# A change to a kernel

A Trainium2 kernel in raw Bass. Each change is traced through the code before it is run; then its result is given, and at the end why.

## The inputs

The reference program's inputs, by name, type and shape:

~~~text
x: float32 [64, 256, 256]
ctx_1024: float32 [64, 120, 256]
mask_Bx1xS2_bk0: bool [64, 1, 120]
L0_xattn_W_out: float32 [256, 256]
L0_xattn_scale: float32 []
L0_xattn_log_C: float32 []
L0_ffn_cn_w1: float32 [256, 256]
L0_ffn_cn_b1: float32 [256]
L0_ffn_cn_w2: float32 [256, 128]
L0_ffn_cn_b2: float32 [128]
L0_ffn_cn_w3: float32 [128, 64]
L0_ffn_cn_b3: float32 [64]
L0_ffn_cn_w4: float32 [64, 1]
L0_ffn_cn_b4: float32 [1]
L0_ffn_gc_w1: float32 [256, 128]
L0_ffn_gc_b1: float32 [128]
L0_ffn_gc_w2: float32 [128, 64]
L0_ffn_gc_b2: float32 [64]
L0_ffn_gc_w3: float32 [64, 1]
L0_ffn_gc_b3: float32 [1]
L0_ffn_adaptive_range: float32 [1]
~~~

## The kernel

This version passes the check below. Parts that the changes do not touch are left out, as marked.

~~~python
from contextlib import ExitStack
import concourse.bass as bass
from concourse import mybir
ALU = mybir.AluOpType
ACT = mybir.ActivationFunctionType
AX = mybir.AxisListType
F32 = mybir.dt.float32
F16 = mybir.dt.float16
U8 = mybir.dt.uint8
P = 128
EPS = 1e-5
MASKED = -1e30
# ... lines 13 to 18 left out
        self.eng, self.seen = eng, {}
# ... lines 20 to 23 left out
def xattn_ffn_kernel(nc, x, ctx, mask, W_out, scale, log_C,
                     cn_w1, cn_b1, cn_w2, cn_b2, cn_w3, cn_b3, cn_w4, cn_b4,
                     gc_w1, gc_b1, gc_w2, gc_b2, gc_w3, gc_b3, adaptive_range, out):
    NB, S, E = x.shape
    KEYS = ctx.shape[1]
    H, DH = 16, 16
    TT = S // P
    EK = E // P
# ... lines 32 to 37 left out
    GROUP = 8
    CB = 2
    CT = CB * S
    CHUNKS = GROUP // CB
    CYCLES = 3
    PASSES = CYCLES * CHUNKS
    UPDATES = (CYCLES - 1) * CHUNKS
    NORM_LAG = 3
    LAG = 4
    XR = 16
    NLOAD = 4
    BANK = 512
    NGROUPS = NB // GROUP
    with ExitStack() as stack:
        def sb(name, shape, dt=F32):
            return stack.enter_context(nc.sbuf_tensor(name, shape, dt))
# ... lines 54 to 58 left out
        wo_in = sb("wo_in", [P, EK, E])
        wo_t = sb("wo_t", [P, EK, E])
        w1 = sb("w1", [P, EK, E])
        w1_twist = sb("w1_twist", [P, EK, E])
# ... lines 63 to 79 left out
        c_tok = sb("c_tok", [P, 1])
# ... lines 81 to 85 left out
        mask_u8 = sb("mask_u8", [NB, KEYS], U8)
        mask_f = sb("mask_f", [NB, KEYS])
        exp_bias = sb("exp_bias", [KEYS, NB])
        xy = sb("xy", [P, XR, TT * E])
        cbuf = sb("cbuf", [KEYS, NLOAD, E])
# ... lines 91 to 97 left out
        neg_mean2 = sb("neg_mean2", [P, XR, TT])
        minus_half = sb("minus_half", [P, TT])
        q_hat = sb("q_hat", [P, TT, E])
# ... lines 101 to 105 left out
        k_hat = sb("k_hat", [KEYS, E])
# ... lines 107 to 112 left out
        o_tok = sb("o_tok", [P, TT, E])
# ... lines 114 to 116 left out
        rstd2 = sb("rstd2", [P, XR, TT])
        f_hat = sb("f_hat", [P, TT, E])
        f_t = sb("f_t", [P, EK, GROUP * S])
        v_t = sb("v_t", [P, EK, GROUP * S])
        f_sum = sb("f_sum", [P, EK, GROUP])
        h1 = sb("h1", [P, 2, EK, CT])
        h2 = sb("h2", [P, 2, CT])
        h3 = sb("h3", [P, 2, S])
        coup = sb("coup", [P, 2, CT])
        move_u = sb("move_u", [P, EK, CT])
        move_v = sb("move_v", [P, EK, CT])
        gh1 = sb("gh1", [P, GROUP])
# ... lines 129 to 148 stand in the diff
        SCORE_BANKS = ((0, 1), (2, 3))
        PV_BANKS = (4, 5)
        TR_BANK = 6
        X_BANK = 7
        U_BANKS, V_BANKS = (0, 1), (2, 3)
        L2_BANKS = (4, 5)
        L3_BANK = TR_BANK
        SMALL_AT = S
        TOKEN_AT = S + 32
        L4_BANK = 7
        def banks(first, n=1):
            return ps_flat[:, first * BANK:(first + n) * BANK]
# ... lines 161 to 164 left out
        s_st = [sem(f"s_st{n}") for n in range(XR)]
# ... lines 166 to 207 left out
        s_coef = sem("s_coef")
        s_tw, s_fac = sem("s_tw"), sem("s_fac")
        s_glob, s_gact, s_gcs = sem("s_glob"), sem("s_gact"), sem("s_gcs")
        s_res = sem("s_res")
        COEFS = 13
# ... lines 213 to 216 left out
        weight_loads = [
# ... lines 218 to 220 left out
            (w3[:], cn_w3),
            (w4col[0:M3, :], cn_w4), (w4col[M3:P, :], cn_w4),
            (g1[:], gc_w1.rearrange("(k p) f -> p k f", p=P)),
            (g2[:], gc_w2),
            (g3col[0:G2, :], gc_w3),
            (b1[:, 0:1], col(cn_b1[0:P])), (b1[:, 1:2], col(cn_b1[P:E])),
            (b2[:], col(cn_b2)),
            (b3[0:M3, :], col(cn_b3)), (b3[M3:P, :], col(cn_b3)),
            (gb1[:], col(gc_b1)),
            (gb2[0:G2, :], col(gc_b2)),
        ]
        for n, one in enumerate((scale, log_C, cn_b4, gc_b3, adaptive_range)):
# ... lines 233 to 245 stand in the diff
            eng.dma_start(mask_u8[:], mask.rearrange("b a k -> b (a k)")).then_inc(s_mask, 16)
            def load(b):
                if b >= XR:
                    wait(s_st[b % XR], 16 * (b // XR))
                if b >= NLOAD:
                    wait(s_stats, 2 * (b - NLOAD + 1))
                eng.dma_start(xy[:, b % XR, :], x[b].rearrange("(p t) e -> p (t e)", t=TT)) \
                   .then_inc(s_ldx[b % NLOAD], 16)
                if b >= NLOAD:
                    wait(s_khat, b - NLOAD + 1)
                    wait(s_va, b - NLOAD + 1)
                eng.dma_start(cbuf[:, b % NLOAD, :], ctx[b]).then_inc(s_ldc[b % NLOAD], 16)
            def store(b):
                wait(s_res, 4 * (b + 1))
                eng.dma_start(out[b].rearrange("(p t) e -> p (t e)", t=TT), xy[:, b % XR, :]) \
                   .then_inc(s_st[b % XR], 16)
            late = []
            for kind, i in slots():
# ... lines 264 to 272 stand in the diff
                    for dst, src in weight_loads:
                        eng.dma_start(dst, src).then_inc(s_w, 16)
                    load(2)
                elif 0 <= i + 4 < NB and i >= -1:
                    load(i + 4)
            for b in late:
                store(b)
            for n in range(XR):
                eng.wait_ge(s_st[n], 16 * (NB // XR))
        @block.gpsimd
        def _(eng):
            wait = Waits(eng)
# ... lines 285 to 296 left out
            def prepare(b):
# ... lines 298 to 301 left out
                eng.tensor_scalar(var1[:], mv1[:, b % 2, :, 1], EPS, None, ALU.add).then_inc(s_var, 1)
                wait(s_qhat, 2 * b)
                eng.tensor_scalar(neg_mean1[:], mv1[:, b % 2, :, 0], -1.0, None, ALU.mult).then_inc(s_mean, 1)
                wait(s_var, b + 1)
                eng.tensor_tensor(rstd1[:, b % 2, :], var1[:], minus_half[:], ALU.pow).then_inc(s_rstd, 1)
            def values(b):
# ... lines 308 to 310 left out
                eng.tensor_scalar(va[:, b % 3, :, 0:DH], cbuf[:, b % NLOAD, :].rearrange("k (h d) -> k h d", d=DH),
                                  1.0, None, ALU.mult).then_inc(s_va, 1)
            def query_hat(b):
# ... lines 314 to 316 left out
                for t in range(TT):
                    eng.tensor_scalar(q_hat[:, t, :], xy[:, b % XR, t * E:(t + 1) * E],
                                      neg_mean1[:, t:t + 1], rstd1[:, b % 2, t:t + 1],
                                      ALU.add, ALU.mult).then_inc(s_qhat, 1)
            def key_hat(b):
                wait(s_kinv, b + 1)
                wait(s_klo, b)
                eng.tensor_scalar(k_hat[:], cbuf[:, b % NLOAD, :], k_inv[:, 0:1], K_SCALE, ALU.mult, ALU.mult) \
                   .then_inc(s_khat, 1)
            def norm_2(b):
                wait(s_mv2, 2 * (b + 1))
                wait(s_rstd2, b)
                at = b % XR
                eng.tensor_scalar(var2[:], mv2[:, :, 1], EPS, None, ALU.add).then_inc(s_var2, 1)
                eng.tensor_scalar(neg_mean2[:, at, :], mv2[:, :, 0], -1.0, None, ALU.mult).then_inc(s_mean2, 1)
                wait(s_var2, b + 1)
                eng.tensor_tensor(rstd2[:, at, :], var2[:], minus_half[:], ALU.pow).then_inc(s_rstd2, 1)
                wait(s_rstd2, b + 1)
                wait(s_mean2, b + 1)
                wait(s_ftr, b)
                for t in range(TT):
                    eng.tensor_scalar(f_hat[:, t, :], xy[:, b % XR, t * E:(t + 1) * E],
                                      neg_mean2[:, at, t:t + 1], rstd2[:, at, t:t + 1],
                                      ALU.add, ALU.mult).then_inc(s_fhat, 1)
            def update_v(g, chunk):
                turn, number = UPDATES * g + chunk, CHUNKS * g + chunk
                tok = slice(chunk * CT, (chunk + 1) * CT)
                wait(s_uv, 2 * EK * (number + 1))
                wait(s_coup, CB * (turn + 1))
                wait(s_vupd, EK * number)
                for m in range(EK):
                    eng.tensor_tensor(move_v[:, m, :], f_t[:, m, tok], coup[:, turn % 2, :], ALU.mult) \
                       .then_inc(s_mvv, 1)
                for m in range(EK):
                    wait(s_mvv, EK * number + m + 1)
# ... lines 352 to 380 stand in the diff
                step(2, co_b2[:], c1, c2, ALU.add)
                step(3, co_a2[:], c12[:], -1.0, 1.0, ALU.mult, ALU.add, scalar=True)
                step(4, c3b2[:], c3, co_b2[:], ALU.mult)
                step(5, c3a2[:], c3, co_a2[:], ALU.mult)
                step(6, co_a3[:], co_a2[:], c3b2[:], ALU.subtract)
                step(7, co_b3[:], co_b2[:], c3a2[:], ALU.add)
                step(8, tb(a3_r), tb(co_a3), deviation, ALU.mult)
                step(9, tb(b3_r), tb(co_b3), deviation, ALU.mult)
                step(10, x_fac[:], a3_r[:], 1.0, None, ALU.add, scalar=True)
# ... lines 390 to 414 stand in the diff
                    early = i * GROUP + GROUP + LAG
                    if early + 2 < NB:
                        prepare(early + 2)
                        query_hat(early + 2)
# ... lines 419 to 439 stand in the diff
            wait(s_pool0, 8)
            eng.tensor_copy(ident16[:], ident[:]).then_inc(s_vec0, 1)
            wait(s_mask, 16)
            eng.tensor_copy(mask_f[:], mask_u8[:]).then_inc(s_vec0, 1)
            def constants():
                wait(s_w, n_weights)
                eng.memset(w4rep[:], 0.0).then_inc(s_vec0, 1)
                eng.tensor_scalar(half_b4[:], scal[:, 2:3], 0.5, None, ALU.mult).then_inc(s_vec0, 1)
                eng.tensor_scalar(half_gb3[:], scal[:, 3:4], 0.5, None, ALU.mult).then_inc(s_vec0, 1)
                eng.tensor_scalar(neg_sign[:], sign[:], -1.0, None, ALU.mult).then_inc(s_vec0, 1)
                eng.tensor_scalar(w1_twist[:, 1, :], w1[:, 0, :], sign[:, 0:1], None, ALU.mult).then_inc(s_vec0, 1)
                eng.tensor_scalar(u_scale[:], scal[:, 0:1], 1.0 / (Q_SCALE * K_SCALE * DH ** 0.5), None, ALU.mult) \
                   .then_inc(s_vec0, 1)
                eng.tensor_scalar(g3rep[0:G2, :], ones[0:G2, :], g3col[0:G2, 0:1], None, ALU.mult).then_inc(s_vec0, 1)
                wait(s_vec0, 9)
                eng.tensor_scalar(w4rep[0:M3, 0, :], ones[0:M3, :], w4col[0:M3, 0:1], None, ALU.mult).then_inc(s_vec0, 1)
                eng.tensor_scalar(w4rep[M3:P, 1, :], ones[M3:P, :], w4col[M3:P, 0:1], None, ALU.mult).then_inc(s_vec0, 1)
                eng.tensor_scalar(c_tok[:], scal[:, 4:5], 0.3, None, ALU.mult).then_inc(s_vec0, 1)
                eng.tensor_scalar(c_glob[:], scal[:, 4:5], 0.7, None, ALU.mult).then_inc(s_vec0, 1)
                eng.tensor_scalar(w1_twist[:, 0, :], w1[:, 1, :], neg_sign[:, 0:1], None, ALU.mult) \
                   .then_inc(s_vec0, 1)
                wait(s_act0, 1)
                eng.tensor_scalar(shift[:], clip[:], -EXP_ROOM, 0.0, ALU.add, ALU.max).then_inc(s_vec0, 1)
                wait(s_pe0, 2)
                eng.tensor_copy(wo_t[:].rearrange("p k e -> p (k e)"), banks(X_BANK)).then_inc(s_vec0, 1)
                wait(s_vec0, 16)
                eng.tensor_scalar(exp_bias[:], banks(TR_BANK)[0:KEYS, 0:NB], MASKED, shift[0:KEYS, 0:1],
                                  ALU.mult, ALU.subtract).then_inc(s_vec0, 1)
            def stats(b):
                wait(s_ldx[b % NLOAD], 16 * (b // NLOAD + 1))
                for t in range(TT):
                    wait(s_mv, 2 * b)
                    eng.bn_stats(stats1[:, t, :], xy[:, b % XR, t * E:(t + 1) * E]).then_inc(s_stats, 1)
# ... lines 473 to 487 left out
            def key_inverse(b):
# ... lines 489 to 493 left out
                eng.tensor_scalar(t_scale[:, b % 4, :], k_amax[:], u_scale[0:KEYS, 0:1], 1.0, ALU.mult, ALU.mult) \
                   .then_inc(s_tsc, 1)
            HEAD = 4 * 2 * DH
            def kz_heads(b, part):
                z = kz[:, b % 2, 0, part, 0, :]
                return bass.AP(z.tensor, z.offset, [list(z.ap[0]), [2 * HEAD, PAIRS], [HEAD + DH, 2], [1, DH]])
# ... lines 500 to 515 left out
            def query_high(b):
# ... lines 517 to 519 left out
                eng.tensor_scalar(q_part(b, 0), q_pairs, Q_SCALE, None, ALU.mult).then_inc(s_qhi, 1)
            def query_low(b):
                wait(s_qhi, b + 1)
                eng.scalar_tensor_tensor(q_part(b, 1), q_pairs, Q_SCALE, q_part(b, 0),
                                         ALU.mult, ALU.subtract).then_inc(s_qlo, 1)
# ... lines 525 to 528 left out
            def q_stack(b, t):
# ... lines 530 to 532 left out
                eng.tensor_copy(q_st[:, b % 2, :, t * P:(t + 1) * P],
                                banks(TR_BANK).bitcast(F16).rearrange("p (a q) -> p a q", q=P)).then_inc(s_qst, 1)
            def k_stack(b, n):
# ... lines 536 to 538 left out
                eng.tensor_copy(k_st[:, b % 2, n * PAIRS:(n + 1) * PAIRS, :],
                                banks(TR_BANK).bitcast(F16)[:, 0:PAIRS * KEYS].rearrange("p (a q) -> p a q", q=KEYS)) \
                   .then_inc(s_kst, 1)
            def divide(b):
                for t in range(TT):
                    heads = banks(PV_BANKS[t]).rearrange("p (h s) -> p h s", s=SLOT)
# ... lines 545 to 547 left out
                for t in range(TT):
                    heads = banks(PV_BANKS[t]).rearrange("p (h s) -> p h s", s=SLOT)
                    wait(s_inv, 2 * b + t + 1)
                    wait(s_oftr, b)
                    eng.tensor_tensor(o_tok[:, t, :].rearrange("p (h d) -> p h d", d=DH), heads[:, :, 0:DH],
                                      inv_sum[:, t, :].unsqueeze(2).to_broadcast([P, H, DH]), ALU.mult) \
                       .then_inc(s_otok, 1)
            def attn_features(b):
                wait(s_oftr, b + 1)
                wait(s_proj, b)
                eng.tensor_copy(of_t[:].rearrange("p k q -> p (k q)"), banks(X_BANK)).then_inc(s_oft, 1)
            def residual(b):
                wait(s_proj, b + 1)
                eng.tensor_tensor(xy[:, b % XR, :], xy[:, b % XR, :], banks(X_BANK), ALU.add).then_inc(s_y, 1)
            def stats_2(b):
                wait(s_y, b + 1)
                wait(s_mv2, 2 * b)
                for t in range(TT):
                    eng.bn_stats(stats2[:, t, :], xy[:, b % XR, t * E:(t + 1) * E]).then_inc(s_stats2, 1)
# ... lines 567 to 571 left out
            def first_layer_out(g, chunk):
                number = CHUNKS * g + chunk
                tok = slice(chunk * CT, (chunk + 1) * CT)
                if g:
                    wait(s_upd, EK * (UPDATES * (g - 1) + CHUNKS + chunk + 1))
                for m in range(EK):
                    wait(s_l1, 2 * EK * number + EK + m + 1)
                    eng.tensor_copy(v_t[:, m, tok], banks(V_BANKS[m])).then_inc(s_uv, 1)
                for m in range(EK):
                    wait(s_h1, EK * (PASSES * g + chunk) + m + 1)
                    eng.tensor_copy(f_t[:, m, tok], banks(U_BANKS[m])).then_inc(s_uv, 1)
            def couple(g, p):
                turn, chunk = UPDATES * g + p, slot_of(p)[1]
                wait(s_th, turn + 1)
                wait(s_gcs, g + 1)
                for b in range(CB):
                    c = coup[:, turn % 2, b * S:(b + 1) * S]
                    eng.tensor_scalar(c, c, c_tok[:, 0:1], c_batch[:, chunk * CB + b:chunk * CB + b + 1],
                                      ALU.mult, ALU.add).then_inc(s_coup, 1)
            def update_u(g, p):
                cyc, chunk = slot_of(p)
                turn, number = UPDATES * g + p, CHUNKS * g + chunk
                tok = slice(chunk * CT, (chunk + 1) * CT)
                wait(s_coup, CB * (turn + 1))
                if cyc == 0:
                    wait(s_uv, 2 * EK * (number + 1))
                else:
                    wait(s_vupd, EK * (number + 1))
                    wait(s_h1, EK * (PASSES * g + p + 1))
                wait(s_upd, EK * turn)
                for m in range(EK):
                    eng.tensor_tensor(move_u[:, m, :], v_t[:, m, tok], coup[:, turn % 2, :], ALU.mult) \
                       .then_inc(s_mvu, 1)
                for m in range(EK):
                    wait(s_mvu, EK * turn + m + 1)
# ... lines 607 to 614 stand in the diff
                    at = y[:, :, part * q:(part + 1) * q]
                    eng.tensor_tensor(at, at, twisted[:, b % 2, :, source * q:(source + 1) * q], op).then_inc(s_res, 1)
            def second_norm(b):
                residual(b)
                stats_2(b)
            late, early = [], None
            for kind, i in slots():
                if kind == "attention":
                    new, nxt, old, last = i + 2, i + 1, i - 2, i - NORM_LAG
                    fresh, ahead, past = new < NB and i != early, 0 <= nxt < NB, 0 <= old < NB
                    if 0 <= last < NB and i != early:
                        second_norm(last)
                    if ahead:
                        q_stack(nxt, 0)
                    if past:
                        divide(old)
                    if fresh:
                        stats(new)
                    if i == -2:
# ... lines 634 to 643 stand in the diff
                        key_inverse(new)
                    if ahead:
                        k_stack(nxt, 0)
                    if past:
                        attn_features(old)
                    if fresh:
                        query_high(new)
                        key_high(new)
                    if ahead:
                        k_stack(nxt, 1)
                    if fresh:
                        query_low(new)
# ... lines 656 to 661 stand in the diff
                    if early - NORM_LAG < NB:
# ... lines 663 to 668 stand in the diff
                        key_scale(new)
                        key_inverse(new)
# ... lines 671 to 684 stand in the diff
                            query_low(new)
                            key_low(new)
                        if new < NB and p == CHUNKS:
                            query_twice(new)
# ... lines 689 to 694 stand in the diff
            wait = Waits(eng)
            wait(s_w, n_weights)
            eng.activation(clip[:], scal[:, 1:2], ACT.Exp).then_inc(s_act0, 1)
            def tanh(b, n):
                wait(s_score, NG * b + n + 1)
                wait(s_tsc, b + 1)
                if b >= 2:
                    wait(s_pv, 2 * (b - 2) + n // 2 + 1)
                first = SCORE_BANKS[n % 2][0]
                eng.activation(probs[:, b % 2, n * HG:(n + 1) * HG, :].rearrange("k h q -> k (h q)"),
                               banks(first, 2)[0:KEYS, :], ACT.Tanh, scale=t_scale[:, b % 4, :]).then_inc(s_tanh, 1)
            def exp(b, n):
                wait(s_tanh, NG * b + 2 * n + 2)
                p = probs[:, b % 2, 2 * n * HG:2 * (n + 1) * HG, :].rearrange("k h q -> k (h q)")
                eng.activation(p, p, ACT.Exp, scale=clip[0:KEYS, 0:1], bias=exp_bias[:, b:b + 1]).then_inc(s_exp, 1)
            def attn_out(b, n):
# ... lines 711 to 713 left out
                eng.activation(o_t[:, b % 2, 2 * n:2 * n + 2, :].rearrange("p c q -> p (c q)"),
                               banks(PV_BANKS[n]), ACT.Copy).then_inc(s_ot, 1)
            def features(b):
                wait(s_ftr, b + 1)
                if b >= GROUP:
                    g, chunk = b // GROUP, b % GROUP // CB
                    wait(s_h1, EK * (PASSES * (g - 1) + (CYCLES - 1) * CHUNKS + chunk + 1))
                    wait(s_glob, 3 * g)
                at = b % GROUP
                for k in range(EK):
                    eng.activation(f_t[:, k, at * S:(at + 1) * S], banks(X_BANK)[:, k * S:(k + 1) * S],
                                   ACT.Identity, accum_out=f_sum[:, k, at:at + 1]).then_inc(s_ft, 1)
            def gelu1(g, p):
                (cyc, chunk), n = slot_of(p), PASSES * g + p
                if n >= 2:
                    wait(s_l2, n - 1)
                for m in range(EK):
                    if cyc == 0:
                        wait(s_l1, 2 * EK * (CHUNKS * g + chunk) + m + 1)
                        source = banks(U_BANKS[m])
                    else:
                        wait(s_upd, EK * (UPDATES * g + p - CHUNKS) + m + 1)
                        source = f_t[:, m, chunk * CT:(chunk + 1) * CT]
                    eng.activation(h1[:, p % 2, m, :], source, ACT.Gelu, bias=b1[:, m:m + 1]).then_inc(s_h1, 1)
            def gelu2(g, p):
                n = PASSES * g + p
                wait(s_l2, n + 1)
                if n >= 2:
                    wait(s_l3, n - 1)
                eng.activation(h2[:, p % 2, :], banks(L2_BANKS[p % 2]), ACT.Gelu, bias=b2[:, 0:1]).then_inc(s_h2, 1)
            def gelu3(g, p):
                n = PASSES * g + p
                wait(s_l3, n + 1)
                if n >= 2:
                    wait(s_ztok, n - 1)
                eng.activation(h3[:, p % 2, :], banks(L3_BANK)[:, 0:S], ACT.Gelu, bias=b3[:, 0:1]).then_inc(s_h3, 1)
            def tanh4(g, p):
                turn = UPDATES * g + p
                wait(s_l4, turn + 1)
                if turn >= 2:
                    wait(s_mvu, EK * (turn - 1))
                    before, cyc_before = (turn - 2) // UPDATES, (turn - 2) % UPDATES // CHUNKS
                    if cyc_before == 0:
                        wait(s_mvv, EK * (CHUNKS * before + (turn - 2) % UPDATES + 1))
                eng.activation(coup[:, turn % 2, :], banks(L4_BANK), ACT.Tanh, scale=0.5,
# ... lines 759 to 768 stand in the diff
                    on, past = 0 <= i < NB, 0 <= i - 1 < NB
                    if on:
                        tanh(i, 0)
                        tanh(i, 1)
                        exp(i, 0)
                    if 0 <= i - LAG < NB:
                        features(i - LAG)
                    if past:
                        attn_out(i - 1, 1)
                    if on:
                        tanh(i, 2)
                        tanh(i, 3)
                        exp(i, 1)
                        attn_out(i, 0)
                else:
                    glob = banks(TR_BANK)[:, SMALL_AT:SMALL_AT + 3 * GROUP]
                    gelu1(i, 0)
                    for p in range(PASSES + 2):
                        if p == 0:
                            wait(s_glob, 3 * i + 1)
                            eng.activation(gh1[:], glob[:, 0:GROUP], ACT.Gelu, bias=gb1[:, 0:1], scale=1.0 / S) \
                               .then_inc(s_gact, 1)
                        if 0 <= p - 2 < UPDATES:
                            tanh4(i, p - 2)
                        if p == 1:
                            wait(s_glob, 3 * i + 2)
                            eng.activation(gh2[0:G2, :], glob[0:G2, GROUP:2 * GROUP], ACT.Gelu, bias=gb2[0:G2, 0:1]) \
                               .then_inc(s_gact, 1)
                        if p == 1:
                            wait(s_glob, 3 * i + 3)
                            wait(s_gcs, i)
# ... lines 800 to 814 stand in the diff
            reader = {}
            def claim(*which):
                for bank in which:
                    for step in reader.get(bank, ()):
                        wait(*step)
            def read_by(s, n, *which):
                for bank in which:
                    reader[bank] = [(s, n)]
            wait(s_pool0, 4)
            wait(s_w, n_weights)
            for k in range(EK):
                for m in range(EK):
                    last = eng.transpose(banks(X_BANK)[:, k * E + m * P:k * E + (m + 1) * P],
# ... lines 828 to 830 left out
            eng.transpose(banks(TR_BANK)[0:KEYS, 0:NB], mask_f[:], ident[0:NB, 0:NB]).then_inc(s_pe0, 1)
            read_by(s_vec0, 17, X_BANK, TR_BANK)
            def query_stack(b, t):
                wait(s_qhl, b + 1)
                claim(TR_BANK)
                dst = banks(TR_BANK).bitcast(F16)
# ... lines 837 to 840 left out
                read_by(s_qst, 2 * b + t + 1, TR_BANK)
            def key_stack(b, n):
                wait(s_kz, b + 1)
                claim(TR_BANK)
                dst = banks(TR_BANK).bitcast(F16)
# ... lines 846 to 850 left out
                read_by(s_kst, 2 * b + n + 1, TR_BANK)
            def scores(b, n):
# ... lines 853 to 856 left out
                for j in range(HG):
                    h = n * HG + j
                    last = eng.matmul(banks(pair_of_banks[0], 2)[0:KEYS, j * S:(j + 1) * S],
# ... lines 860 to 862 left out
            def weighted_values(b, n):
# ... lines 864 to 866 left out
                for c in (2 * n, 2 * n + 1):
                    for j in range(HG):
                        h = c * HG + j
                        last = eng.matmul(banks(PV_BANKS[n])[j * SLOT:(j + 1) * SLOT, (c % 2) * S:(c % 2 + 1) * S],
# ... lines 871 to 874 left out
            def attn_to_tokens(b):
                wait(s_ot, 2 * (b + 1))
                for t in range(TT):
                    claim(PV_BANKS[t])
                    for c in range(NG):
                        last = eng.transpose(banks(PV_BANKS[t])[:, c * P:(c + 1) * P],
# ... lines 881 to 883 left out
            def attn_to_features(b):
                wait(s_otok, 2 * (b + 1))
                claim(X_BANK)
                for k in range(EK):
                    for t in range(TT):
                        last = eng.transpose(banks(X_BANK)[:, k * S + t * P:k * S + (t + 1) * P],
# ... lines 890 to 892 left out
            def project(b):
                wait(s_oft, b + 1)
                claim(X_BANK)
                for t in range(TT):
                    for k in range(EK):
                        last = eng.matmul(banks(X_BANK)[:, t * E:(t + 1) * E], of_t[:, k, t * P:(t + 1) * P],
# ... lines 899 to 901 left out
            def norm_to_features(b):
                wait(s_fhat, 2 * (b + 1))
                claim(X_BANK)
                for k in range(EK):
                    for t in range(TT):
                        last = eng.transpose(banks(X_BANK)[:, k * S + t * P:k * S + (t + 1) * P],
# ... lines 908 to 910 left out
            def layer1(g, chunk):
                wait(s_ft, 2 * (g * GROUP + (chunk + 1) * CB))
                number = CHUNKS * g + chunk
                for weights, where in ((w1, U_BANKS), (w1_twist, V_BANKS)):
                    for m in range(EK):
                        claim(where[m])
                        for k in range(EK):
                            last = eng.matmul(banks(where[m]), weights[:, k, m * P:(m + 1) * P],
                                              f_t[:, k, chunk * CT:(chunk + 1) * CT], start=(k == 0), stop=(k == EK - 1))
                        last.then_inc(s_l1, 1)
                for m in range(EK):
                    reader[V_BANKS[m]] = [(s_uv, 2 * EK * number + m + 1)]
                    reader[U_BANKS[m]] = [(s_uv, 2 * EK * number + EK + m + 1)]
            def layer2(g, p):
                n = PASSES * g + p
                bank = L2_BANKS[p % 2]
                claim(bank)
                for k in range(EK):
                    wait(s_h1, EK * n + k + 1)
                    last = eng.matmul(banks(bank), w2[:, k, :], h1[:, p % 2, k, :], start=(k == 0), stop=(k == EK - 1))
                last.then_inc(s_l2, 1)
                read_by(s_h2, n + 1, bank)
            def layer3(g, p):
                n = PASSES * g + p
# ... lines 935 to 937 left out
                for b in range(CB):
                    last = eng.matmul(banks(L3_BANK)[b * M3:(b + 1) * M3, 0:S], w3[:],
                                      h2[:, p % 2, b * S:(b + 1) * S], start=True, stop=True,
                                      tile_position=(0, b * M3))
                last.then_inc(s_l3, 1)
            def layer4(g, p):
                turn = UPDATES * g + p
                wait(s_h3, PASSES * g + p + 1)
                claim(L4_BANK)
                for b in range(CB):
                    last = eng.matmul(banks(L4_BANK)[:, b * S:(b + 1) * S], w4rep[:, b, :], h3[:, p % 2, :],
                                      start=True, stop=True)
                last.then_inc(s_l4, 1)
                read_by(s_th, turn + 1, L4_BANK)
            def token_output(g, p):
# ... lines 953 to 959 stand in the diff
            def global_net(g, layer):
                dst = banks(TR_BANK)[:, SMALL_AT:SMALL_AT + 3 * GROUP]
                if layer == 0:
                    wait(s_ft, 2 * (g + 1) * GROUP)
                    for k in range(EK):
                        last = eng.matmul(dst[:, 0:GROUP], g1[:, k, :], f_sum[:, k, :], start=(k == 0), stop=(k == EK - 1))
                else:
                    wait(s_gact, 3 * g + layer)
                    if layer == 1:
                        last = eng.matmul(dst[0:G2, GROUP:2 * GROUP], g2[:], gh1[:], start=True, stop=True)
                    else:
                        last = eng.matmul(dst[:, 2 * GROUP:3 * GROUP], g3rep[0:G2, :], gh2[0:G2, :],
                                          start=True, stop=True)
                last.then_inc(s_glob, 1)
            early = None
            for kind, i in slots():
                if kind == "attention":
                    nxt, done, old = i + 1, i - 1, i - 2
                    on, ahead, past, older = 0 <= i < NB, 0 <= nxt < NB, 0 <= done < NB, 0 <= old < NB
                    if on and i != early:
# ... lines 980 to 983 left out
                    if 0 <= i - LAG < NB:
                        norm_to_features(i - LAG)
# ... lines 986 to 989 left out
                    if past:
                        weighted_values(done, 1)
# ... lines 992 to 1002 left out
                    if older:
                        project(old)
                else:
                    early = i * GROUP + GROUP + LAG
                    claim(TR_BANK)
                    layer1(i, 0)
                    for p in range(PASSES + 2):
                        if p == 0:
                            global_net(i, 0)
                        if p == 1:
                            global_net(i, 2)
                        if p == PASSES and early < NB:
# ... lines 1015 to 1020 stand in the diff
                            layer1(i, p + 1)
                        if 0 <= p - 1 < PASSES:
                            layer3(i, p - 1)
                        if p == PASSES and early < NB:
                            scores(early, 1)
                        if p + 1 < CHUNKS and p != 1:
# ... lines 1027 to 1033 stand in the diff
        'L0_ffn_cn_w1', 'L0_ffn_cn_b1', 'L0_ffn_cn_w2', 'L0_ffn_cn_b2', 'L0_ffn_cn_w3', 'L0_ffn_cn_b3',
        'L0_ffn_cn_w4', 'L0_ffn_cn_b4', 'L0_ffn_gc_w1', 'L0_ffn_gc_b1', 'L0_ffn_gc_w2', 'L0_ffn_gc_b2',
        'L0_ffn_gc_w3', 'L0_ffn_gc_b3', 'L0_ffn_adaptive_range']
def kernel(**inputs):
    import numpy as _np
    import concourse.bacc as _bacc
    from concourse import mybir as _mybir
    from concourse.bass_utils import run_bass_kernel_spmd as _run
    nc = _bacc.Bacc("TRN2", target_bir_lowering=False, num_devices=1)
    arrays, args = {}, []
    for name in _INS:
        a = _np.ascontiguousarray(inputs[name])
        a = a.reshape(a.shape or (1,))
# ... lines 1047 to 1053 left out
~~~

## The check

Each version is built for the chip and then run in the instruction-level simulator with its race detector on. The run must end, and the outputs must be finite and agree with the reference within bounds. A version can fail by a data race, a semaphore race, a deadlock, NaN or inf, wrong values, a read of memory that it has not written, or a refusal by the build. The simulator fills memory that was never written with NaN and refuses most reads of bytes that still belong to an earlier tile. The race detector takes semaphore waits and drains, with what follows from them, as order. Queue order serves between TensorE's matmuls and transposes, except in the row-tile case below; on another engine it does not order a compute instruction's write after an earlier compute instruction's read, whatever the distance. It also counts as data races, when nothing orders them, two engines on one PSUM bank and 32-partition quadrant, reads included; two matmuls from different row tiles of one tiling mode into one bank and quadrant; and two Pool instructions in which different Q7 cores both read or both write the same 16 partitions, the cores being counted from each operand's start partition. A wait on an engine's compute instruction covers its earlier compute instructions. Most reads of SBUF or PSUM bytes last written under another tensor's name are refused, padding included.

## Change 1, to the kernel above

~~~diff
--- before.py
+++ after.py
@@ -129,20 +129,20 @@
         gh2 = sb("gh2", [P, GROUP])
         gth = sb("gth", [P, GROUP])
         c_batch = sb("c_batch", [P, GROUP])
-        PT = TT * CB
-        tok_th = sb("tok_th", [P, CHUNKS, CYCLES, PT])
-        tok_c = sb("tok_c", [P, CYCLES, PT])
-        c12 = sb("c12", [P, PT])
-        co_a2 = sb("co_a2", [P, PT])
-        co_b2 = sb("co_b2", [P, PT])
-        c3b2 = sb("c3b2", [P, PT])
-        c3a2 = sb("c3a2", [P, PT])
-        co_a3 = sb("co_a3", [P, PT])
-        co_b3 = sb("co_b3", [P, PT])
-        a3_r = sb("a3_r", [P, PT])
-        b3_r = sb("b3_r", [P, PT])
-        x_fac = sb("x_fac", [P, PT])
-        x_add = sb("x_add", [P, PT])
+        GT = TT * GROUP
+        tok_th = sb("tok_th", [P, CYCLES, GT])
+        tok_c = sb("tok_c", [P, CYCLES, GT])
+        c12 = sb("c12", [P, GT])
+        co_a2 = sb("co_a2", [P, GT])
+        co_b2 = sb("co_b2", [P, GT])
+        c3b2 = sb("c3b2", [P, GT])
+        c3a2 = sb("c3a2", [P, GT])
+        co_a3 = sb("co_a3", [P, GT])
+        co_b3 = sb("co_b3", [P, GT])
+        a3_r = sb("a3_r", [P, GT])
+        b3_r = sb("b3_r", [P, GT])
+        x_fac = sb("x_fac", [P, GT])
+        x_add = sb("x_add", [P, GT])
         twisted = sb("twisted", [P, 2, TT, E])
         ps = stack.enter_context(nc.psum_tensor("ps", [P, 8, BANK], F32))
         ps_flat = ps[:].rearrange("p b n -> p (b n)")
@@ -233,13 +233,15 @@
             weight_loads.append((scal[:, n:n + 1], one.partition_broadcast(P)))
         n_weights = 16 * len(weight_loads)
         def slots():
-            for i in range(-2, NB + LAG + 1):
+            for i in range(-2, NB + LAG):
                 yield "attention", i
                 done = i - LAG
                 if done >= 0 and (done + 1) % GROUP == 0:
                     yield "ffn", done // GROUP
         def slot_of(p):
             return p // CHUNKS, p % CHUNKS
+        def late_share(i):
+            return 2 if i >= GROUP and (i - LAG) % GROUP == 0 else 1
         @block.sync
         def _(eng):
             wait = Waits(eng)
@@ -264,9 +266,9 @@
                 if kind != "attention":
                     late = list(range(i * GROUP, (i + 1) * GROUP))
                     continue
-                for b in late[:2]:
+                for b in late[:late_share(i)]:
                     store(b)
-                late = late[2:]
+                late = late[late_share(i):]
                 if i == -2:
                     load(0)
                     load(1)
@@ -352,29 +354,28 @@
                     wait(s_mvu, EK * turn + m + 1)
                     eng.tensor_tensor(v_t[:, m, tok], v_t[:, m, tok], move_v[:, m, :], ALU.subtract) \
                        .then_inc(s_vupd, 1)
-            def coefficients(g, chunk):
-                number = CHUNKS * g + chunk
-                done = COEFS * number
+            def coefficients(g):
+                done = COEFS * g
                 wait(s_ttok, g + 1)
                 wait(s_gcs, g + 1)
-                wait(s_tw, TT * CB * number)
-                wait(s_fac, TT * CB * number)
-                first = (g * GROUP + chunk * CB) % XR
+                wait(s_tw, TT * GROUP * g)
+                wait(s_fac, TT * GROUP * g)
+                first = g * GROUP % XR
                 def step(needs, out, *args, scalar=False):
                     nonlocal count
                     wait(s_coef, done + needs)
                     (eng.tensor_scalar if scalar else eng.tensor_tensor)(out, *args).then_inc(s_coef, 1)
                     count += 1
                 count = 0
-                by_batch = c_batch[:, chunk * CB:(chunk + 1) * CB].unsqueeze(1).to_broadcast([P, CYCLES * TT, CB])
-                all_c = tok_c[:].rearrange("p c (t b) -> p (c t) b", b=CB)
-                deviation = rstd2[:, first:first + CB, :].rearrange("p b t -> p t b")
-                minus_mean = neg_mean2[:, first:first + CB, :].rearrange("p b t -> p t b")
+                by_batch = c_batch[:].unsqueeze(1).to_broadcast([P, CYCLES * TT, GROUP])
+                all_c = tok_c[:].rearrange("p c (t b) -> p (c t) b", b=GROUP)
+                deviation = rstd2[:, first:first + GROUP, :].rearrange("p b t -> p t b")
+                minus_mean = neg_mean2[:, first:first + GROUP, :].rearrange("p b t -> p t b")
                 def tb(buf):
-                    return buf[:].rearrange("p (t b) -> p t b", b=CB)
+                    return buf[:].rearrange("p (t b) -> p t b", b=GROUP)
                 c1, c2, c3 = (tok_c[:, n, :] for n in range(CYCLES))
                 step(0, tok_c[:].rearrange("p c a -> p (c a)"),
-                     tok_th[:, chunk].rearrange("p c a -> p (c a)"), c_tok[:, 0:1], 1.0, ALU.mult, ALU.mult,
+                     tok_th[:].rearrange("p c a -> p (c a)"), c_tok[:, 0:1], 1.0, ALU.mult, ALU.mult,
                      scalar=True)
                 step(1, all_c, all_c, by_batch, ALU.add)
                 step(2, c12[:], c1, c2, ALU.mult)
@@ -390,25 +391,20 @@
                 step(10, tb(x_add), tb(a3_r), minus_mean, ALU.mult)
                 assert count == COEFS
             def factors(b):
-                number = b // CB
-                wait(s_coef, COEFS * (number + 1))
+                wait(s_coef, COEFS * (b // GROUP + 1))
                 if b >= 2:
                     wait(s_res, 4 * (b - 1))
                 for t in range(TT):
-                    one = t * CB + b % CB
+                    one = t * GROUP + b % GROUP
                     eng.tensor_scalar(twisted[:, b % 2, t, :], xy[:, b % XR, t * E:(t + 1) * E],
                                       neg_mean2[:, b % XR, t:t + 1], b3_r[:, one:one + 1],
                                       ALU.add, ALU.mult).then_inc(s_tw, 1)
                 for t in range(TT):
-                    one = t * CB + b % CB
+                    one = t * GROUP + b % GROUP
                     wait(s_tw, TT * b + t + 1)
                     eng.tensor_scalar(xy[:, b % XR, t * E:(t + 1) * E], xy[:, b % XR, t * E:(t + 1) * E],
                                       x_fac[:, one:one + 1], x_add[:, one:one + 1],
                                       ALU.mult, ALU.add).then_inc(s_fac, 1)
-            def finish(g, chunk):
-                coefficients(g, chunk)
-                for b in range(CB):
-                    factors(g * GROUP + chunk * CB + b)
             early, late = None, []
             for kind, i in slots():
                 if kind == "ffn":
@@ -419,21 +415,22 @@
                         key_hat(early + 2)
                     for chunk in range(CHUNKS):
                         update_v(i, chunk)
-                    late = [(i, chunk) for chunk in range(CHUNKS)]
+                    late = list(range(i * GROUP, (i + 1) * GROUP))
                     continue
-                if 0 <= i - NORM_LAG < NB:
-                    norm_2(i - NORM_LAG)
+                if i == early:
+                    coefficients((i - LAG) // GROUP - 1)
+                for b in late[:late_share(i)]:
+                    factors(b)
+                late = late[late_share(i):]
                 if i + 2 < NB and i != early:
                     prepare(i + 2)
                     query_hat(i + 2)
                     key_hat(i + 2)
+                if 0 <= i - NORM_LAG < NB:
+                    norm_2(i - NORM_LAG)
                 if i + 2 < NB:
                     values(i + 2)
-                for one in late[:1]:
-                    finish(*one)
-                late = late[1:]
-            for one in late:
-                finish(*one)
+            coefficients(NGROUPS - 1)
         @block.vector
         def _(eng):
             wait = Waits(eng)
@@ -607,8 +604,18 @@
                     if cyc == 0:
                         wait(s_mvv, EK * number + m + 1)
                     eng.tensor_tensor(f_t[:, m, tok], f_t[:, m, tok], move_u[:, m, :], ALU.add).then_inc(s_upd, 1)
+            def twist_source(b):
+                wait(s_tw, TT * b)
+                wait(s_coef, COEFS * NGROUPS)
+                wait(s_res, 4 * (b - 1))
+                for t in range(TT):
+                    one = t * GROUP + b % GROUP
+                    eng.tensor_scalar(twisted[:, b % 2, t, :], xy[:, b % XR, t * E:(t + 1) * E],
+                                      neg_mean2[:, b % XR, t:t + 1], b3_r[:, one:one + 1],
+                                      ALU.add, ALU.mult).then_inc(s_tw, 1)
             def combine(b):
                 wait(s_fac, TT * (b + 1))
+                wait(s_tw, TT * (b + 1))
                 q = E // 4
                 y = xy[:, b % XR, :].rearrange("p (t e) -> p t e", t=TT)
                 for part, (source, op) in enumerate(((2, ALU.add), (3, ALU.subtract), (0, ALU.subtract), (1, ALU.add))):
@@ -634,10 +641,6 @@
                         constants()
                     if ahead:
                         q_stack(nxt, 1)
-                    if i != early:
-                        for b in late[:CB]:
-                            combine(b)
-                        late = late[CB:]
                     if fresh:
                         key_max(new)
                         key_scale(new)
@@ -656,6 +659,9 @@
                         key_low(new)
                         query_twice(new)
                         key_twice(new)
+                    for b in late[:late_share(i)]:
+                        combine(b)
+                    late = late[late_share(i):]
                 else:
                     early = i * GROUP + GROUP + LAG
                     new = early + 2
@@ -663,6 +669,7 @@
                         second_norm(early - NORM_LAG)
                     first_layer_out(i, 0)
                     first_layer_out(i, 1)
+                    first_layer_out(i, 2)
                     if new < NB:
                         stats(new)
                         key_max(new)
@@ -671,14 +678,14 @@
                     for p in range(PASSES):
                         if p == 0:
                             wait(s_gact, 3 * (i + 1))
-                            wait(s_coef, COEFS * CHUNKS * i)
+                            wait(s_coef, COEFS * i)
                             eng.tensor_scalar(c_batch[:], gth[:], c_glob[:, 0:1], 0.1, ALU.mult, ALU.add) \
                                .then_inc(s_gcs, 1)
                         if p < UPDATES:
                             couple(i, p)
                             update_u(i, p)
-                        if p + 2 < CHUNKS:
-                            first_layer_out(i, p + 2)
+                        if p == 0:
+                            first_layer_out(i, 3)
                         if new < NB and p == CHUNKS - 1:
                             query_high(new)
                             key_high(new)
@@ -689,6 +696,7 @@
                             key_twice(new)
                     late = list(range(i * GROUP, (i + 1) * GROUP))
             for b in late:
+                twist_source(b)
                 combine(b)
         @block.scalar
         def _(eng):
@@ -759,10 +767,19 @@
                                bias=half_b4[:, 0:1]).then_inc(s_th, 1)
             def token_tanh(g):
                 wait(s_ztok, PASSES * (g + 1))
-                wait(s_coef, COEFS * CHUNKS * g)
-                eng.activation(tok_th[:].rearrange("p n c a -> p (n c a)"),
-                               banks(TR_BANK)[:, TOKEN_AT:TOKEN_AT + PASSES * PT], ACT.Tanh, scale=0.5,
+                wait(s_coef, COEFS * g)
+                eng.activation(tok_th[:].rearrange("p c a -> p (c a)"),
+                               banks(TR_BANK)[:, TOKEN_AT:TOKEN_AT + CYCLES * GT], ACT.Tanh, scale=0.5,
                                bias=half_b4[:, 0:1]).then_inc(s_ttok, 1)
+            def x_part(b):
+                wait(s_coef, COEFS * NGROUPS)
+                wait(s_tw, TT * (b + 1))
+                wait(s_fac, TT * b)
+                for t in range(TT):
+                    one = t * GROUP + b % GROUP
+                    here = xy[:, b % XR, t * E:(t + 1) * E]
+                    eng.activation(here, here, ACT.Identity, scale=x_fac[:, one:one + 1],
+                                   bias=x_add[:, one:one + 1]).then_inc(s_fac, 1)
             wait(s_vec0, 17)
             for kind, i in slots():
                 if kind == "attention":
@@ -800,15 +817,20 @@
                             eng.activation(gth[:], glob[:, 2 * GROUP:3 * GROUP], ACT.Tanh, scale=0.5,
                                            bias=half_gb3[:, 0:1]).then_inc(s_gact, 1)
                             gelu1(i, p + 1)
+                        last_cycle = UPDATES < p < PASSES
+                        if last_cycle:
+                            gelu2(i, p)
                         if 0 <= p - 1 < PASSES:
                             gelu3(i, p - 1)
                         if p + 1 < CHUNKS and p != 1:
                             gelu1(i, p + 1)
-                        if p < PASSES:
+                        if p < PASSES and not last_cycle:
                             gelu2(i, p)
                         if CHUNKS <= p + 1 < PASSES:
                             gelu1(i, p + 1)
                     token_tanh(i)
+            for b in range(NB - GROUP, NB):
+                x_part(b)
         @block.tensor
         def _(eng):
             wait = Waits(eng)
@@ -953,7 +975,7 @@
                 (cyc, chunk), n = slot_of(p), PASSES * g + p
                 wait(s_h3, n + 1)
                 for t in range(TT):
-                    at = TOKEN_AT + chunk * CYCLES * PT + cyc * PT + t * CB
+                    at = TOKEN_AT + (cyc * TT + t) * GROUP + chunk * CB
                     last = eng.matmul(banks(TR_BANK)[:, at:at + CB], h3[:, p % 2, t * P:(t + 1) * P],
                                       w4rep[:, :, 0], start=True, stop=True)
                 last.then_inc(s_ztok, 1)
@@ -1015,6 +1037,9 @@
                             scores(early, 0)
                         if 0 <= p - 2 < UPDATES:
                             layer4(i, p - 2)
+                        last_cycle = UPDATES < p < PASSES
+                        if last_cycle:
+                            layer2(i, p)
                         if p >= 2:
                             token_output(i, p - 2)
                         if p == 1:
@@ -1027,7 +1052,7 @@
                             layer1(i, p + 1)
                         if p == 0:
                             global_net(i, 1)
-                        if p < PASSES:
+                        if p < PASSES and not last_cycle:
                             layer2(i, p)
                     read_by(s_ttok, i + 1, TR_BANK)
 _INS = ['x', 'ctx_1024', 'mask_Bx1xS2_bk0', 'L0_xattn_W_out', 'L0_xattn_scale', 'L0_xattn_log_C',
~~~

### Trace

1. Hunks in order.
 - Tail buffers go from `PT` (4) to `GT` (16) columns; `tok_th` becomes `[P, CYCLES, GT]`.
 - `slots()` loses its last trip; `late_share(i)` is new.
 - Sync stores `late_share(i)` batches per slot instead of 2.
 - Pool: `coefficients(g)` is per group; `factors(b)` indexes `t * GROUP + b % GROUP`; `finish` is gone; the slot order becomes coefficients, factors, prepare, norm_2, values; the last group keeps only coefficients.
 - Vector: `twist_source` is added, `combine` also waits `s_tw` and moves to the slot's end, `first_layer_out` 2 and 3 come earlier, the `s_coef` scale changes.
 - Scalar: `token_tanh` has a new range expression for the same columns, `x_part` is new, `gelu2` is earlier for p = 9..11.
 - Tensor: `token_output` columns change and `layer2` is earlier for p = 9..11.

2. Space and layout. Twelve buffers grow by 48 bytes, or 144 for `tok_c`, per partition: under 1 KiB. `token_output` writes `TOKEN_AT + (cyc*TT + t)*GROUP + chunk*CB`, two wide. From S = 256 (X_BANK holds EK·S = 512 columns), TOKEN_AT = 288. First (0,0,0): 288..289. Last (2,1,3): 288+40+6 = 334..335. All 48 columns of `CYCLES * GT` are written before `wait(s_ztok, PASSES * (g + 1))`, within the 512-column bank. `(t b)` with b = GROUP matches `one = t * GROUP + b % GROUP`. `by_batch` is [P, 6, 8], like `all_c`.

3. Does the count reach COEFS? The calls are needs 0,1,2,2,3,4,5,6,7,8,9,10,10: thirteen. `first = g*GROUP % XR` is 0 or 8, so `first:first+8` stays inside 16.

4. Is every batch retired without the extra slot? The final wait `16 * (NB // XR)` makes NB a multiple of 16. FFN g follows slot 8g+11. Group 0: slot 12 gives two (12-4 = 8), slots 13..18 one each: 0,1 / 2 / ... / 7. Sync, Pool and Vector use the same share. The last but one group finishes at NB+2, inside the range ending NB+3. FFN NGROUPS-1 comes after NB+3, and `for b in late` handles its batches on Vector and Sync. Attention reaches `features(NB-1)` at NB+3 and `norm_2(NB-1)` at NB+2, so nothing is cut.

5. Do loads still find stored slots? Slot 12 stores 0 and 1, then load 16 waits `s_st[0]`. Slot 13 stores 2, load 17 needs batch 1; slot 14 stores 3, load 18 needs 2. Stores stay ahead. Load 16 is first used by stats(16) in Vector slot 14, after combine(0) and combine(1) at slot 12's end, so no loop forms.

6. Can the new Pool order lock up? In slot 12 Pool blocks in `coefficients(0)` on `s_ttok`. The FFN needs from Pool `update_v`, issued earlier, and prepare(14)/key_hat(14) precede it. Tensor slot 12 needs norm_2(8), issued in slot 11. norm_2(9) waits `s_ftr` 9, from norm_to_features(8) in Tensor slot 12, which does not need norm_2(9). Vector combine(0) waits factors(0), ahead of norm_2(9). In slot 13 factors(2) waits `s_res` 4, combine(0) in slot 12. The forward edges hold in later slots: Pool's slot i-1 needs Tensor slot i-1, and Vector's closing combine needs only Pool's leading factors. The waits inside `values` and `prepare` are partly left out.

7. Does norm_2(16) overwrite `neg_mean2` slot 0 while Pool's own earlier factors(0) may be reading? Queue order is no shield on Pool. norm_2(16) waits `s_mv2` 34, from Vector slot 19; Vector had by then passed `wait(s_fac, TT*(b+1))` for batch 0. That covers factors and coefficients of group 0. The next coefficients wait `s_tw` and `s_fac` at `TT*GROUP*g` before rewriting `b3_r`, `x_fac`, `x_add`. `tok_th` and `c_batch` are guarded by `s_coef` at COEFS·g.

8. `first_layer_out(i, 2)` before the p loop: is it a cycle? It needs layer1(2), in Tensor p = 1 behind global_net(i,2), which waits `s_gact` 3g+2 from gh2 on Scalar; no Vector step is behind that. layer1(2) claims banks freed by first_layer_out(1), and `gelu1(2)` needs layer2(0) only. Vector then runs stats and keys for Pool, then `couple(0)`, waiting tanh4(0) at Scalar p = 2 through layer4(0), the first piece of Tensor p = 2. layer1(3) needs chunk 2's copies, already made; first_layer_out(3) follows update_u(0), whose `s_mvv` comes from update_v(0). No cycle. The copies wait `s_l1` and `s_h1` per bank, so no bank is shared with Tensor or Scalar.

9. Last cycle, p = 9. Tensor: layer4(7) waits gelu3(7) from Scalar p = 8; layer2(9) waits gelu1(9), end of Scalar p = 8, and claims bank 5 from gelu2(7). Scalar: tanh4(7), then `gelu2(9)` waits `s_l2` 10 and layer3(7), then `gelu3(8)` waits layer3(8) and token_output(6). layer3(8) uses gelu2(8), earlier. `gelu1(10)` waits update_u(6), whose tanh4(6) was p = 8. p = 10 and 11 repeat with no layer4, each pair already issued. On TR_BANK, token_output(p-2) still waits gelu3(p-2), and layer2 touches only banks 4 and 5. layer3's opening lines are left out, but its order against token_output is unchanged.

10. The tail splits work among engines. b = NB-8: `twist_source` needs `s_tw` 2(NB-8), already awaited by Vector in combine(NB-9), and `s_coef` COEFS·NGROUPS, covering Pool's `b3_r` and `neg_mean2`. `twisted[b%2]` was last read by combine(b-2), covered by `s_res` 4(b-1). `x_part` waits `s_tw` 2(b+1), after the twist's read of `xy`, and `s_fac` 2b before adding to `s_fac`. Combine waits both counts, then the store waits `s_res`.

11. Can mixed incrementers meet a wait early? Pool's `s_tw` increments end at 2(NB-8); Vector's begin after that value was awaited. Scalar's first `s_fac` increment also follows 2(NB-8). Both handovers are ordered. Pool's final coefficients wait 2(NB-8) and Vector starts only after their `s_coef`, so only Pool's increments meet it.

12. Operand legality: `x_part` uses Identity with [P,1] SBUF scale and bias; the Trainium skill's ScalarE page says an ACTIVATE computes func(scale·in + bias) with per-partition pointers. `x_fac` and `x_add` are complete at step thirteen. x·x_fac + x_add equals Pool's form.

13. Weighing: no fault was followed to a failure. The riskiest access is Scalar's in-place write of `xy` in `x_part` against Vector's read, closed by `wait(s_tw, TT * (b + 1))`. Residual risk lies in left-out waits of moved calls. The forecast is a pass.

Verdict before the run: it passes the check (chance of passing: 86 in 100).

### Result

The version passed the check.

## Why change 1 passed

A near version failed with a data race:

~~~text
RaceCondition: Single-core race (core 0)
READ(xy) without proper synchronization with prior op WRITE(xy) which is Pool instruction #1240, but this READ is only synchronized with Pool instructions through #1239.
Prior Instruction I-3271 :  PL TensorScalarPtr wait:S[s_tw]>=113 out=[dt.float32@xy_set+4096:[[8192, 128], [1, 256]]] in=[dt.float32@xy_set+4096:[[8192, 128], [1, 256]], dt.float32@x_fac_set:[[16, 128], [1, 1]], dt.float32@x_add_set:[[16, 128], [1, 1]]] op0=AluOpType.mult reverse0=False op1=AluOpType.add reverse1=False apply_transpose=False is_tensor_scalar_addr=False is_scalar_tensor_tensor=False is_tensor_tensor_scan=False negate_second_output=False  update:S[s_fac]++1
[cut]
~~~

From that version to this one:

~~~diff
--- before.py
+++ after.py
@@ -234,5 +234,5 @@
         n_weights = 16 * len(weight_loads)
         def slots():
-            for i in range(-2, NB + LAG + 1):
+            for i in range(-2, NB + LAG):
                 yield "attention", i
                 done = i - LAG
~~~

The weakest place is the split of the last group between engines. `for i in range(-2, NB + LAG):` stops before i equals the last group's `early`, so Pool never calls `factors` on the last eight batches. `twist_source`, `x_part` and `combine` alone handle them, ordered by `s_tw`, `s_fac` and `s_res`.

The near version keeps slot NB + LAG. There i equals `early`, `late_share(i)` is 2, and Pool runs `factors` on the first two of those batches, while `x_part` still covers `range(NB - GROUP, NB)`.

The message's `wait:S[s_tw]>=113` gives TT·b + t + 1 = 113, so b = 56, t = 0. Its offset 4096 is ring slot 56 % 16 = 8 times 512 elements. That is Pool's in-place write in `factors(56)`, the first batch of the last group if NB is 64. The message does not name the reader; it is likely `x_part(56)`. That waits `s_tw` 114, which Pool's two twist instructions meet, up to #1239, and `s_fac` 112. Neither covers #1240. The deciding rule, from the check, is that only waits and drains, with what follows from them, order two engines.

On a chip. No chip run of this version is shown, and a pass in the simulator leaves that open.

The trace in hindsight. The forecast was right. Steps 4, 10 and 11 decided it: step 4 places the last FFN after slot NB+3, and step 11's "Pool's `s_tw` increments end at 2(NB-8)" is what the shorter range secures. The trace never noted that one more slot would hit `early` again.

Two false statements, both in step 8. The first: "`gelu1(2)` needs layer2(0) only". It also waits `s_l1` for layer1(2), through `wait(s_l1, 2 * EK * (CHUNKS * g + chunk) + m + 1)`; the no-cycle finding stands. The second: "no Vector step is behind that". gh2 waits `s_glob` from global_net(i, 1), which Tensor issues after layer1(1), and layer1(1) claims banks that Vector's first_layer_out(0) frees. That call precedes first_layer_out(2) on Vector, so this makes no cycle either.

Steps 6 and 9 left some unprinted waits open (in `values`, `prepare` and layer3's first lines); the pass settles them for this run.

To carry over. When the tail of a loop's work moves to other engines, check that the loop's last trip cannot still give the old engine that work, and that each shared semaphore's handover count holds at that trip.
